# A change to a kernel

A Trainium2 kernel in Tile. Each change is traced through the code before it is run; then its result is given, and at the end why.

## The inputs

From the reference program:

~~~python
kernel_name = 'mk_gnn_resnorm_d4_gnn_r8_44db38'
~~~

The reference program's inputs, by name, type and shape:

~~~text
x: float32 [6250, 128]
src: int32 [100000]
dst: int32 [100000]
edge_attr_128: float32 [100000, 128]
edge_type_3: int32 [100000]
edge_weight: float32 [100000]
L0_gnn_u: float32 [64, 128]
L0_gnn_W0: float32 [128, 384]
L0_gnn_b0: float32 [128]
L0_gnn_W1: float32 [128, 128]
L0_gnn_b1: float32 [128]
L0_gnn_W2: float32 [128, 128]
L0_gnn_b2: float32 [128]
L0_gnn_g0: float32 [128]
L0_gnn_bt0: float32 [128]
L0_gnn_g1: float32 [128]
L0_gnn_bt1: float32 [128]
L0_gnn_g2: float32 [128]
L0_gnn_bt2: float32 [128]
L1_gnn_W: float32 [128, 128]
L1_gnn_b: float32 [128]
L2_gnn_Wmsg: float32 [3, 256, 128]
L2_gnn_bmsg: float32 [3, 128]
L2_gnn_Wupd: float32 [256, 128]
L2_gnn_bupd: float32 [128]
L2_gnn_gamma: float32 [128]
L2_gnn_beta: float32 [128]
L3_gnn_W: float32 [128, 128]
L3_gnn_b: float32 [128]
L3_gnn_gamma: float32 [128]
L3_gnn_beta: float32 [128]
~~~

## The kernel

This version passes the check below. Parts that the changes do not touch are left out, as marked.

~~~python
import math
from contextlib import ExitStack
import concourse.bass as bass
import concourse.tile as tile
from concourse import mybir
from concourse._compat import with_exitstack
from concourse.masks import make_identity
F32 = mybir.dt.float32
F16 = mybir.dt.float16
BF16 = mybir.dt.bfloat16
I32 = mybir.dt.int32
AF = mybir.ActivationFunctionType
OP = mybir.AluOpType
AX = mybir.AxisListType
N, E, D = 6250, 100000, 128
NW = 49
NP = NW * 128
NB = 13
CH = E // 128
ET = E - CH * 128
UN = 11
EPS = 1e-5
NBD, CB, NCH = 23, 34, 782
LROW = 2304
NG = 10
LEAD = 3
NLEV = 17
NST = 12
X1, X2, X3 = 3072, 2048, 2816
TW = 640.0
SX = 1024.0
SY = 256.0
SWT = 4096.0
SA = 64.0
KGROUPS = [[0], [1, 2], [3, 4], [5]]
WB, RINGS = 4, ((8, 7, 14), (6, 6, 12))
PACE, PACEA, PSTART = 1.4, 0.08, 7
DF, SF, YB, PRE = (1.2, 0.93, 1.2), 1.0, 4, 20
BA = 6
NOSYNC = mybir.DependencyInfo(mybir.DependencyClass.NoSync, mybir.DependencyReason.DATA)
def quant(q, sg):
    q = min(max(q, 0.0), 1.0)
    return N * q * q + sg * 2.0 * N * q * math.sqrt(q * (1.0 - q) / E)
def window(c0, c1, sg=6.0, pad=3):
    lo = int(math.floor(quant(128.0 * c0 / E, -sg))) - pad
    hi = int(math.ceil(quant(128.0 * c1 / E, sg))) + pad + 1
    return max(lo, 0), min(hi, NP)
WIN = [window(c, c + 1) for c in range(NCH)]
WINB = [window(CB * b, CB * b + CB, 5.0) for b in range(NBD)]
def cols(x, k):
    return min(512, x - 512 * k)
def blocks(x):
    return (x + 511) // 512
def pairs(x, k):
    r = []
    for b in range(NBD):
        x0, x1 = max(WINB[b][0], 512 * k), min(WINB[b][1], 512 * k + 512, x)
        if x0 < x1:
            r.append((b, x0, x1))
    return r
def bands(x):
    return max(b for b in range(NBD) if WINB[b][0] < x) + 1
B1, B2, B3 = bands(X1), bands(X2), bands(X3)
def spans(ks):
    span = {}
    for k in ks:
# ... lines 67 to 85 left out
class Gnn:
    def __init__(self, ctx, tc, a, out):
        self.ctx, self.tc, self.nc, self.a, self.out = ctx, tc, tc.nc, a, out
        self.const = ctx.enter_context(tc.tile_pool(name="const", bufs=1))
        self.dram = ctx.enter_context(tc.tile_pool(name="dram", bufs=1, space=bass.MemoryType.DRAM))
    def setup(self):
        nc, tc, a = self.nc, self.tc, self.a
        c = self.const
        self.ident = c.tile([128, 128], F32, name="ident")
        make_identity(nc, self.ident)
    def load_weights(self, wt):
# ... lines 97 to 104 left out
        def brow(name, src):
            return load(name, bass.AP(tensor=src.tensor, offset=src.offset, ap=[[0, 128], [1, 128]]), [128, 128])
# ... lines 107 to 124 left out
    def prepare_weights(self, tile):
        nc, a, c, wt = self.nc, self.a, self.const, self.wt
        def tr(name, src, pool=c):
            p = tile()
            nc.tensor.transpose(p, src, self.ident)
# ... lines 130 to 144 left out
        for t in range(3):
            for k, dst in ((0, self.m2[:, t, :]), (1, self.p2[:, 1 + t, :])):
# ... lines 147 to 149 left out
                nc.scalar.copy(dst, p)
# ... lines 151 to 164 left out
        nc.vector.tensor_scalar(row[:, 0:512], lo, 2048.0, None, op0=OP.mult)
# ... lines 166 to 179 left out
    def load_x(self, pool):
        nc, a = self.nc, self.a
        self.xn = pool.tile([128, NW, 128], F32, name="xn")
        nc.vector.memset(self.xn[:, NW - 1, :], 0.0)
        nc.scalar.dma_start(self.xn[:, 0:NW - 1, :], a["x"][0:128 * (NW - 1)].rearrange("(w p) d -> p w d", p=128))
        nc.scalar.dma_start(self.xn[0:N - 128 * (NW - 1), NW - 1, :], a["x"][128 * (NW - 1):N])
    def x_block(self, wk, b, bufs=2):
        nc, a = self.nc, self.a
        k = min(4, NW - 4 * b)
        t = wk.tile([128, 4, 128], F32, name="xb", bufs=bufs)
        if b < NB - 1:
            nc.sync.dma_start(t, self.rows_ap(a["x"], b, k))
        else:
            nc.vector.memset(t[:, 0, :], 0.0)
            nc.sync.dma_start(t[0:N - 512 * b, 0, :], a["x"][512 * b:N])
        return t[:, 0:k, :]
    def transpose_block(self, ps, wk, b, bufs=2, x=None):
        nc = self.nc
        k = min(4, NW - 4 * b)
        if x is None:
            x = self.xn[:, 4 * b:4 * b + k, :]
        p = ps.tile([128, 512], F32, name="xtr", bufs=1)
        for j in range(k):
            nc.tensor.transpose(p[:, 128 * j:128 * j + 128], x[:, j, :], self.ident)
        t = wk.tile([128, 512], F32, name="xt", bufs=bufs)
        nc.scalar.copy(t[:, 0:128 * k], p[:, 0:128 * k])
        return t
    def bcast(self, p, col, b):
        for j in range(min(4, NW - 4 * b)):
            self.nc.tensor.transpose(p[:, 128 * j:128 * j + 128],
                                     col[:, 4 * b + j:4 * b + j + 1].to_broadcast([128, 128]), self.ident)
    def rsqrt(self, wk, r, v):
        nc = self.nc
        f = v.shape[1]
        t = wk.tile([128, 4, 4], F32, name="rsq", bufs=6)
        i, h, b = t[:, 0, 0:f].bitcast(I32), t[:, 1, 0:f], t[:, 2, 0:f]
        nc.vector.tensor_scalar(h, v, EPS, None, op0=OP.add)
        nc.vector.tensor_scalar(i, h.bitcast(I32), 1, None, op0=OP.arith_shift_right)
        nc.vector.tensor_scalar(r.bitcast(I32), i, -1.0, 1597463007.0, op0=OP.mult, op1=OP.add)
        for _ in range(3):
# ... lines 220 to 226 stand in the diff
        for j in range(k):
            nc.vector.bn_stats(s[:, j, :], y[:, j, :])
        for j in range(k):
            nc.vector.bn_aggr(mv[:, j, :], s[:, j, :])
        r = wk.tile([128, 4], F32, name="lnr", bufs=6)
        if table:
            nc.vector.tensor_scalar(r[:, 0:k], mv[:, 0:k, 1], EPS, None, op0=OP.add)
            nc.scalar.activation(r[:, 0:k], r[:, 0:k], AF.Sqrt)
            nc.vector.reciprocal(r[:, 0:k], r[:, 0:k])
        else:
            self.rsqrt(wk, r[:, 0:k], mv[:, 0:k, 1])
# ... lines 238 to 244 stand in the diff
                                        op0=OP.subtract, op1=OP.mult)
    def rows_ap(self, d, b, k):
        return d[512 * b:512 * b + 128 * k].rearrange("(j p) d -> p j d", p=128)
    def stats_block(self, wk, b):
        nc = self.nc
        k = min(4, NW - 4 * b)
        s = slice(4 * b, 4 * b + k)
        st, f3 = self.st[:, s], self.f3[:, s]
        nc.vector.tensor_scalar(st[:, :, 5], st[:, :, 0], 1.0, None, op0=OP.max)
        nc.vector.tensor_copy(st[:, :, 11], st[:, :, 5])
        nc.vector.tensor_scalar(st[:, :, 10], st[:, :, 5], SX, None, op0=OP.mult)
        nc.vector.reciprocal(st[:, :, 5], st[:, :, 5])
        nc.vector.tensor_mul(f3, st[:, :, 1:4], st[:, :, 5:6].to_broadcast([128, k, 3]))
        nc.vector.tensor_scalar(st[:, :, 6], st[:, :, 4], 1.0, None, op0=OP.add)
        m = wk.tile([128, 2, 4], F32, name="dm")
        nc.vector.tensor_scalar(m[:, 0, :k], st[:, :, 6], 0.0, None, op0=OP.is_gt)
        nc.vector.tensor_scalar(m[:, 1, :k], m[:, 0, :k], -1.0, 1.0, op0=OP.mult, op1=OP.add)
        nc.vector.tensor_mul(st[:, :, 6], st[:, :, 6], m[:, 0, :k])
        nc.vector.tensor_add(st[:, :, 6], st[:, :, 6], m[:, 1, :k])
        nc.scalar.activation(st[:, :, 6], st[:, :, 6], AF.Sqrt)
        nc.vector.reciprocal(st[:, :, 6], st[:, :, 6])
        nc.vector.tensor_mul(st[:, :, 6], st[:, :, 6], m[:, 0, :k])
        nc.vector.tensor_scalar(st[:, :, 8], st[:, :, 5], 1.0 / SX, None, op0=OP.mult)
        nc.vector.tensor_scalar(st[:, :, 9], st[:, :, 5], 1.0 / SY, None, op0=OP.mult)
        nc.vector.tensor_scalar(st[:, :, 7], st[:, :, 6], SX, None, op0=OP.mult)
    def self_l1(self, wk, b, acc, cd):
        nc = self.nc
        k = min(4, NW - 4 * b)
        x = self.xn[:, 4 * b:4 * b + k, :]
        for j in range(k):
            xs = wk.tile([128, 128], F32, name="n1x")
            nc.scalar.activation(xs, x[:, j, :], AF.Copy, scale=self.st[:, 4 * b + j, cd:cd + 1])
            nc.tensor.matmul(acc[:, 128 * j:128 * j + 128], xs, self.ident, start=False, stop=False,
                             skip_group_check=True)
    def node_l1(self, ps, wk, b, acc, cs):
        nc = self.nc
        k = min(4, NW - 4 * b)
        x = self.xn[:, 4 * b:4 * b + k, :]
# ... lines 283 to 288 left out
        for j in range(k):
            nc.vector.scalar_tensor_tensor(y[:, j, :], q[:, j, :], self.st[:, 4 * b + j, cs:cs + 1], self.l1b,
                                           op0=OP.mult, op1=OP.add)
        nc.vector.scalar_tensor_tensor(y[:, 0:k], y[:, 0:k], 0.0, x, op0=OP.max, op1=OP.add)
        self.ln(wk, x, y, k, act=True)
    def self_l2(self, ps, wk, b, xt):
# ... lines 295 to 297 left out
        for j in range(k):
# ... lines 299 to 302 left out
            for t in range(3):
                nc.vector.scalar_tensor_tensor(y[:, j, :], p[:, 1 + t, :], self.f3[:, 4 * b + j, t:t + 1],
                                               y[:, j, :], op0=OP.mult, op1=OP.add)
        return y
    def node_l2(self, ps, wk, b, q, sc, y):
        nc = self.nc
        k = min(4, NW - 4 * b)
        for j in range(k):
            nc.vector.scalar_tensor_tensor(y[:, j, :], q[:, j, :], self.st[:, 4 * b + j, sc:sc + 1], y[:, j, :],
                                           op0=OP.mult, op1=OP.add)
        self.ln(wk, y, y, k, act=True, table=False)
        gb = self.l2gam[:, None, :].to_broadcast([128, k, 128])
        bb = self.l2bet[:, None, :].to_broadcast([128, k, 128])
        nc.vector.tensor_mul(y[:, 0:k], y[:, 0:k], gb)
        nc.vector.tensor_add(y[:, 0:k], y[:, 0:k], bb)
        nc.scalar.activation(y[:, 0:k], y[:, 0:k], AF.Gelu)
        xb = self.xn[:, 4 * b:4 * b + k, :]
        nc.vector.scalar_tensor_tensor(y[:, 0:k], xb, 2.0, y[:, 0:k], op0=OP.mult, op1=OP.add)
        self.ln(wk, xb, y, k, act=True, table=False)
    def turn(self, ps, wk, b, agg):
        q = ps.tile([128, 4, 128], F32, name="n2q", bufs=1)
        for j in range(min(4, NW - 4 * b)):
            self.nc.tensor.transpose(q[:, j, :], agg[:, 128 * j:128 * j + 128], self.ident)
        return q
    def dinv_row(self, ps, wk, scale=1.0):
        nc = self.nc
        p = ps.tile([128, 512], F32, name="xtr", bufs=1)
        nc.tensor.transpose(p[0:NW, 0:128], self.st[:, :, 6], self.ident)
        t = wk.tile([NW, 128], F32, name="dvt", bufs=1)
        nc.scalar.activation(t, p[0:NW, 0:128], AF.Copy, scale=scale)
        nc.sync.dma_start(self.dvd.rearrange("o (w p) -> (o w) p", p=128), t)
    def store_x3(self, z, b, k, d, c):
        nc = self.nc
        for j in range(k):
            nc.scalar.activation(z[:, j, :], self.xn[:, 4 * b + j, :], AF.Copy, scale=self.st[:, 4 * b + j, c:c + 1])
        nc.sync.dma_start(self.rows_ap(d, b, k), z[:, 0:k])
    def node_l3(self, ps, wk, b, agg, h):
        nc = self.nc
        w = min(512, NP - 512 * b)
        z = wk.tile([128, 512], F32, name="n3z")
        dv = wk.tile([128, 512], F32, name="n3dv")
        nc.sync.dma_start(dv[:, :w], bass.AP(tensor=self.dvd.tensor, offset=self.dvd.offset + 512 * b, ap=[[0, 128], [1, w]]))
        nc.vector.tensor_mul(z[:, :w], agg[:, :w], dv[:, :w])
        p = ps.tile([128, 512], F32, name="n3", bufs=1)
        nc.tensor.matmul(p[:, :w], self.l3w, z[:, :w], start=True, stop=True)
# ... lines 348 to 354 stand in the diff
                    nc.sync.dma_start(self.rows_ap(self.out, b, k), self.xn[:, 4 * b:4 * b + k, :])
                else:
                    nc.sync.dma_start(self.out[512 * b:N], self.xn[0:N - 512 * b, 4 * b, :])
            self.bn_out(ps, wk, h, sc, done)
    def token(self, i):
        self.tok.append(i.ins)
    def pace(self, i, act=False):
        tok = self.atok if act else self.tok
        k = int((PACEA if act else PACE) * self.npace[act]) + (4 if act else 26) * PSTART
        self.npace[act] += 1
        if k < len(tok):
            self.tc.add_manual_dep(i.ins, tok[k].name, NOSYNC, reason="pace")
    def check(self, wk, v, bound, op):
        nc = self.nc
        p, f = v.shape
        t = wk.tile([128, 128], F32, name="ck")
        if isinstance(bound, float):
            nc.vector.tensor_scalar(t[:p, :f], v, bound, None, op0=op)
        else:
            nc.vector.tensor_tensor(t[:p, :f], v, bound, op=op)
        self.flag(t[:p, :f])
    def flag(self, v):
        p = v.shape[0]
        self.nc.vector.tensor_reduce(self.bad[:p, self.nbad:self.nbad + 1], v, axis=AX.X, op=OP.max)
        self.nbad += 1
    def front(self, sc):
        nc, tc, a, c = self.nc, self.tc, self.a, self.fc
        ident = self.ident
        self.idh = sc.tile([128, 128], F16, name="idh")
        nc.vector.tensor_copy(self.idh, ident)
        pi = c.tile([128, 3], I32, name="pi")
        nc.gpsimd.iota(pi[:, 0:1], pattern=[[0, 1]], base=0, channel_multiplier=1)
        nc.vector.tensor_scalar(pi[:, 1:2], pi[:, 0:1], 4, None, op0=OP.arith_shift_right)
        nc.vector.tensor_scalar(pi[:, 2:3], pi[:, 0:1], 15, None, op0=OP.bitwise_and)
        pf = c.tile([128, 3], F32, name="pf")
        nc.vector.tensor_copy(pf, pi)
        nc.vector.tensor_scalar(pf[:, 1:2], pf[:, 1:2], 1.0, None, op0=OP.add)
        nc.vector.tensor_scalar(pf[:, 2:3], pf[:, 2:3], 128.0, None, op0=OP.mult)
        self.io = c.tile([128, 648], F16, name="io")
        nc.gpsimd.iota(self.io, pattern=[[1, 648]], base=0, channel_multiplier=0, allow_small_or_imprecise_dtypes=True)
        self.iop = c.tile([128, 648, 2], F16, name="iop")
        nc.vector.tensor_copy(self.iop, self.io[:, :, None].to_broadcast([128, 648, 2]))
        self.iof = c.tile([128, 176], F32, name="iof")
        nc.vector.tensor_copy(self.iof, self.io[:, 0:176])
        self.U = sc.tile([128, 128], F16, name="U")
        nc.vector.tensor_scalar(self.U, self.io[:, 0:128], pf[:, 0:1], None, op0=OP.is_gt)
        self.sel = sc.tile([128, 67], F16, name="sel")
# ... lines 402 to 409 left out
        self.wsb = sc.tile([NW, 1], F32, name="wsb")
        nc.vector.tensor_scalar(self.wsb, pf[0:NW, 0:1], float(LROW), None, op0=OP.mult)
# ... lines 412 to 417 left out
        self.ws = sc.tile([128, NCH], F16, name="ws")
        self.V = sc.tile([128, NCH // 2, 2, 2], F16, name="V")
        self.VD = sc.tile([128, B1 * CB // 2, 3, 2], F16, name="VD")
        self.spill = {n: self.dram.tile([128, NCH, k], dt, name="sp" + n) for n, k, dt in SPILL}
        k1i = sc.tile([128, 3, CB], I32, name="k1i")
        nc.gpsimd.iota(k1i, pattern=[[0, 3], [8, CB]], base=0, channel_multiplier=0)
        self.k1 = sc.tile([128, 3 * CB], F32, name="k1")
        nc.vector.tensor_scalar(self.k1, k1i.rearrange("p a b -> p (a b)"), pf[:, 1:2], None, op0=OP.add)
# ... lines 426 to 428 left out
    def front_group(self, g, wk, ps):
        nc, a = self.nc, self.a
        ident, pf = self.ident, self.pf
# ... lines 432 to 437 left out
        nc.sync.dma_start(win[:, :, 0:R], bass.AP(tensor=a["const"].tensor, offset=a["const"].offset + 3 * NCH + r0,
# ... lines 439 to 444 left out
        for dst, nm in ((t[:, 0, :], "src"), (t[:, 1, :], "dst"), (t[:, 2, :], "edge_type_3"), (wf, "edge_weight")):
            nc.sync.dma_start(dst[:full], a[nm][r0 * 128:(r0 + full) * 128].rearrange("(r p) -> r p", p=128))
            if g == 7:
                nc.sync.dma_start(dst[full:R, 0:ET], a[nm][(r0 + full) * 128:E].rearrange("(r p) -> r p", p=ET))
# ... lines 449 to 452 left out
        nc.vector.scalar_tensor_tensor(f[:R, 5], f[:R, 2], float(NP), f[:R, 0], op0=OP.mult, op1=OP.add)
        pa = ps.tile([128, 512], F32, name="fr", bufs=1)
        pb = ps.tile([128, 512], F32, name="bk", bufs=1)
        def tr(p, q, src):
            o = p[:, 102 * q:102 * q + R]
            nc.tensor.transpose(o, src, ident[:R, :R])
# ... lines 459 to 466 left out
        nc.vector.tensor_scalar(Vv[:, 1], pr(tp), pf[:, 2:3], None, op0=OP.add)
# ... lines 468 to 480 left out
        nc.scalar.activation(one["wt"][:, 0:R], pw, AF.Copy, scale=SA)
        nc.scalar.activation(sta[:, 0:R, 3], pw, AF.Copy, scale=SWT)
        nc.vector.scalar_tensor_tensor(sta[:, 0:R, 4], pw, SWT, sta[:, 0:R, 3], op0=OP.mult, op1=OP.subtract)
        for n, k, dt in SPILL:
            nc.sync.dma_start(self.spill[n][:, sl, :], o[n][:, 0:R, :])
        if nd > 0:
            Dv = self.VD.rearrange("p c v i -> p v c i")[:, :, r0 // 2:(r0 + nd) // 2, :]
            nc.vector.tensor_scalar(db[:, :nd], db[:, :nd], 0.0, TW - 1.0, op0=OP.max, op1=OP.min)
            nc.vector.scalar_tensor_tensor(Dv[:, 0], pr(ty[:, :nd]), TW, pr(db[:, :nd]), op0=OP.mult, op1=OP.add)
            nc.vector.tensor_scalar(Dv[:, 0], Dv[:, 0], 1.0, None, op0=OP.add)
            nc.scalar.copy(Dv[:, 1], pr(sta[:, 0:nd, 3]))
            nc.scalar.copy(Dv[:, 2], pr(sta[:, 0:nd, 4]))
    def sort_to(self, n, w, ps):
        while self.nsort < n:
# ... lines 495 to 498 left out
            if self.pend is not None:
# ... lines 500 to 502 left out
    def sort_front(self, b, w, ps):
# ... lines 504 to 525 left out
        nc.vector.scalar_tensor_tensor(ixf, self.base[:, b:b + 1], float(LROW - 128), self.wsb, op0=OP.min, op1=OP.add)
# ... lines 527 to 529 left out
        for q in range(4):
            k = min(5, 17 - 5 * q)
            S = ps.tile([128, 5, NW, 2], F32, name="S")
            nc.tensor.matmul(S[:, 0:k], self.U, oh[:, 5 * q:5 * q + k], start=True, stop=False, skip_group_check=True)
            for j in range(2 * k):
                nc.tensor.matmul(S[:, j // 2, :, j % 2], self.idh[0:CB, 10 * q + j:10 * q + j + 1].to_broadcast([CB, 128]), Cs, start=False,
                                 stop=(j == 2 * k - 1), skip_group_check=True)
# ... lines 537 to 543 left out
    def sort_back(self, b, w, ps, oh, sl, ix):
# ... lines 545 to 547 left out
        for h0 in range(0, CB // 2, 6):
# ... lines 549 to 554 left out
            for v in range(NV):
                src = self.V[:, :, v] if v < 2 else self.VD[:, :, v - 2]
                self.token(nc.vector.tensor_tensor(pv[:, 0:n, v], oh[:, h0:h1],
                                                   src[:, 17 * b + h0:17 * b + h1, None, :].to_broadcast([128, n, NW, 2]),
                                                   op=OP.mult))
# ... lines 560 to 564 left out
        if b < B1:
# ... lines 566 to 574 left out
            nc.vector.scalar_tensor_tensor(cl[:, 1, 0:NW], gt[:, 2], -TW, cs[:, 2], op0=OP.mult, op1=OP.add)
            if b < B2:
                nc.vector.scalar_tensor_tensor(gt[:, 2], cs[:, 2], 0.0, gt[:, 0], op0=OP.is_gt, op1=OP.subtract)
                nc.vector.tensor_sub(gt[:, 3], gt[:, 0], gt[:, 1])
                nc.vector.scalar_tensor_tensor(self.celle[:, b, 0:NW], gt[:, 3], 65536.0, gt[:, 2], op0=OP.mult, op1=OP.add)
# ... lines 580 to 582 left out
        nc.vector.tensor_scalar(L[:, 0], cs[:, 0], 0.0, float(4352 * 128 * b), op0=OP.is_gt, op1=OP.mult)
        nc.vector.scalar_tensor_tensor(L[:, 1], cs[:, 0], 2048.0, cs[:, 1], op0=OP.mult, op1=OP.add)
        self.token(nc.vector.tensor_add(L[:, 0], L[:, 0], L[:, 1]))
        lp = ce[:, 256:384]
        nc.tensor.transpose(lp[0:NW, 0:128], L[:, 0], self.ident)
        li = w.tile([NW, 128], I32, name="li")
        self.token(nc.vector.tensor_copy(li, lp[0:NW, 0:128]))
        nc.gpsimd.indirect_dma_start(out=self.lst, out_offset=bass.IndirectOffsetOnAxis(ap=ix[:, 0:1], axis=0),
                                     in_=li, in_offset=None)
    def load_level(self, r, w, ps, w48=None):
        nc = self.nc
        n = NW - 1 if w48 is None else w48
        li = w.tile([NW, 128], I32, name="lvi", bufs=3)
        if w48 is None:
# ... lines 597 to 604 left out
        nc.tensor.transpose(p[:, 0:n], lf[0:n], self.ident[0:n, 0:n])
# ... lines 606 to 610 left out
        nc.vector.tensor_scalar(f[:, 0:n], Li[:, 1, 0:n], 0.0, 1000.0, op0=OP.is_equal, op1=OP.mult)
        ei = self.eix[:, :, r] if w48 is None else self.eix[:, NW - 1, r:r + n]
        sl = self.slv[:, 0:NW - 1, r] if w48 is None else self.slv[:, NW - 1, r:r + n]
        nc.vector.tensor_add(sl, f[:, 0:n], Li[:, 2, 0:n])
        nc.vector.tensor_scalar(ei[:, 0:n], Li[:, 1, 0:n], -16.0, 0.0, op0=OP.add, op1=OP.max)
    def l0_group(self, first_group, rs, wss, w, ps, after=None):
        nc, a = self.nc, self.a
        for t0 in range(0, len(wss), 3):
# ... lines 619 to 621 left out
            for j in range(k):
                ws = wss[t0 + j]
                oh = {}
                for q in range(0, len(rs), 4):
# ... lines 626 to 633 left out
                    for i in range(n):
# ... lines 635 to 637 left out
                        nc.gpsimd.indirect_dma_start(out=g[:, 0:128], out_offset=None, in_=a["edge_attr_128"],
                                                     in_offset=bass.IndirectOffsetOnAxis(ap=self.eix[:, ws, r:r + 1], axis=0))
                        nc.tensor.matmul(acc[:, j, 0:129], o[:, i // 2, :, i % 2], g[:, 0:129], start=first, stop=(r == rs[-1]),
                                         skip_group_check=True)
# ... lines 642 to 647 left out
            if after is not None:
                after(wss[t0] + k)
    def l0(self, xs, srt, h1, wt):
        nc, tc = self.nc, self.tc
        with tc.tile_pool(name="gat", bufs=2) as w, ExitStack() as pst:
            self.accp = pst.enter_context(tc.tile_pool(name="accp", bufs=2, space=bass.MemoryType.PSUM))
            ps = srt.enter_context(tc.tile_pool(name="srp", bufs=2, space=bass.MemoryType.PSUM))
            sw = srt.enter_context(tc.tile_pool(name="srt", bufs=2, side="right"))
# ... lines 656 to 658 left out
            for rs, last in GROUPS:
# ... lines 660 to 671 left out
                if self.nsort == NBD + 1 and srt is not None:
                    srt.close()
                    srt = None
                    ps = pst.enter_context(tc.tile_pool(name="srq", bufs=2, space=bass.MemoryType.PSUM))
                    self.hl1 = h1.enter_context(tc.tile_pool(name="hl1p", bufs=1, side="right")).tile(
                        [128, NW, 2, 128], F16, name="hl1")
                    self.bw.append(xs.enter_context(tc.tile_pool(name="bx", bufs=1, side="right")))
                    mp = pst.enter_context(tc.tile_pool(name="n0a", bufs=1, space=bass.MemoryType.PSUM))
                    mw = xs.enter_context(tc.tile_pool(name="n0v", bufs=2, side="right"))
# ... lines 681 to 684 left out
                seen.add(last)
# ... lines 686 to 688 left out
    def open_l1(self, h1):
        hp = h1.enter_context(self.tc.tile_pool(name="lists", bufs=1, side="right"))
# ... lines 691 to 694 left out
    def window_checks(self, wk):
# ... lines 696 to 701 left out
        for c0 in range(0, NCH, 196):
            n = min(196, NCH - c0)
            win = wk.tile([128, 3, 196], F32, name="wn", bufs=1)
            nc.sync.dma_start(win[:, :, 0:n], bass.AP(tensor=a["const"].tensor, offset=a["const"].offset + c0,
                                                      ap=[[0, 128], [NCH, 3], [1, n]]))
            full = min(n, CH - c0)
            def inside(v, p, lo, hi, nd):
# ... lines 709 to 712 left out
                if lo is None:
# ... lines 714 to 724 left out
    def mlp_first(self, n, ps, wk):
        nc, S, h = self.nc, self.S, self.flat
        while self.nmlp < NB and n >= (min(NW, 4 * self.nmlp + 4) if self.nmlp < NB - 1 else NW - 1):
# ... lines 728 to 736 left out
            for j in range(k):
                v = wk.tile([128, 128], F32, name="ve", bufs=2)
                nc.scalar.activation(v, S[:, 4 * b + j, 0:128], AF.Copy, scale=rc[:, j:j + 1])
                nc.tensor.transpose(p[:, 128 * j:128 * j + 128], v, self.ident)
# ... lines 741 to 744 left out
        nc = self.nc
        w = min(512, NP - 512 * b)
        p = ps.tile([128, 512], F32, name="n0", bufs=1)
        nc.tensor.matmul(p[:, :w], self.w0a, xt[:, :w], start=True, stop=False)
        nc.tensor.matmul(p[:, :w], self.w0b, vt[:, :w], start=False, stop=True)
        self.mlp_relu(b, h, p, self.b0, 0)
    def mlp_relu(self, b, h, p, bias, l):
        nc = self.nc
        n0, n1 = 512 * b, min(NP, 512 * b + 512)
        nc.scalar.activation(h[:, n0:n1], p[:, 0:n1 - n0], AF.Relu, bias=bias)
        nc.vector.bn_stats(self.bns[l][:, b, :], h[:, n0:min(N, n1)])
    def bn_scale(self, wk, s, g, bt):
        nc = self.nc
        mv = wk.tile([128, 2], F32, name="bnm")
        nc.vector.bn_aggr(mv, s)
        sc = wk.tile([128, 2], F32, name="bnc")
        nc.vector.tensor_scalar(sc[:, 0:1], mv[:, 1:2], EPS, None, op0=OP.add)
        nc.scalar.activation(sc[:, 0:1], sc[:, 0:1], AF.Sqrt)
        nc.vector.reciprocal(sc[:, 0:1], sc[:, 0:1])
        nc.vector.tensor_mul(sc[:, 0:1], sc[:, 0:1], g)
        nc.vector.tensor_mul(sc[:, 1:2], mv[:, 0:1], sc[:, 0:1])
        nc.vector.tensor_sub(sc[:, 1:2], bt, sc[:, 1:2])
        return sc
    def mlp_rest(self, h, done, xsrc=None):
        nc, tc = self.nc, self.tc
        with tc.tile_pool(name="n0p", bufs=2, space=bass.MemoryType.PSUM) as ps, tc.tile_pool(name="n0w", bufs=2) as wk:
            for l in range(2):
                sc = self.bn_scale(wk, self.bns[l], self.l0g[l], self.l0t[l])
                ws = wk.tile([128, 128], F32, name="n0ws", bufs=1)
                nc.vector.tensor_scalar(ws, self.w12[l], sc[:, 0:1], None, op0=OP.mult)
                p = ps.tile([128, 512], F32, name="n0", bufs=3)
                nc.tensor.matmul(p[:, 0:1], self.w12[l], sc[:, 1:2], start=True, stop=True)
                bi = wk.tile([128, 1], F32, name="n0bi")
                nc.vector.tensor_add(bi, p[:, 0:1], self.l0b[l + 1])
                for b in range(NB):
                    w = min(512, NP - 512 * b)
                    p = ps.tile([128, 512], F32, name="n0", bufs=3)
                    nc.tensor.matmul(p[:, :w], ws, h[:, 512 * b:512 * b + w], start=True, stop=True)
                    self.mlp_relu(b, h, p, bi, l + 1)
            sc = self.bn_scale(wk, self.bns[2], self.l0g[2], self.l0t[2])
            self.bn_out(ps, wk, h, sc, done, xsrc)
    def bn_out(self, ps, wk, h, sc, done, xsrc=None):
# ... lines 787 to 807 stand in the diff
    def build(self):
        nc, tc = self.nc, self.tc
        H = WB // 2
        flip = 0
        for ks in KGROUPS:
            specs = [("t", X1, F16, self.at), ("e", X2, I32, self.ae), ("w", X3, F32, self.aw)]
            span = spans(ks)
            for w0 in range(0, NW, WB):
                wn = min(WB, NW - w0)
                w2 = (wn + 1) // 2
                wk, ps = self.bw[flip % 2 if ks[0] else 0], self.bp
                nh, ne, nw = RINGS[flip % 2 if ks[0] else 0]
                flip += 1
                def pv(x):
                    return x[:, w0:w0 + 2 * w2].rearrange("p (a i) -> p a i", i=2)
                rhs, hot, lhs = {}, {}, {}
                r, off = wk.tile([128, H, RC, 2], F16, name="br", bufs=1), 0
                for b, (x0, x1) in span.items():
                    n, l0 = x1 - x0, WINB[b][0]
                    rhs[b] = r[:, 0:w2, off:off + n]
                    off += n
                    self.pace(nc.vector.tensor_tensor(
                        rhs[b], self.iop[:, None, x0 - l0 + 1:x1 - l0 + 1, :].to_broadcast([128, w2, n, 2]),
                        pv(self.cell[:, b, 1])[:, :, None, :].to_broadcast([128, w2, n, 2]), op=OP.is_equal))
                    hot[b] = wk.tile([128, H, 128, 2], F16, name="bh", bufs=nh)
                    self.pace(nc.vector.tensor_tensor(
                        hot[b][:, 0:w2], self.iop[:, None, 0:128, :].to_broadcast([128, w2, 128, 2]),
                        pv(self.cell[:, b, 0])[:, :, None, :].to_broadcast([128, w2, 128, 2]), op=OP.is_equal))
                for nm, nb, dt, dst in specs:
                    for b in span:
                        if not any(b == q for k in ks if k < blocks(nb) for q, _, _ in pairs(nb, k)):
                            continue
                        lhs[nm, b] = []
                        for m in self.masks(nm, b):
                            l = hot[b]
                            if m is not None:
                                l = wk.tile([128, H, 128, 2], BF16 if nm == "e" else F16, name="bl" + nm,
                                            bufs=ne if nm == "e" else nw)
                                if nm == "w" and b < BA:
                                    for j in range(wn):
                                        self.pace(nc.scalar.activation(l[:, j // 2, :, j % 2], hot[b][:, j // 2, :, j % 2],
                                                                       AF.Copy, scale=m[:, w0 + j:w0 + j + 1]), True)
                                else:
                                    self.pace(nc.vector.tensor_tensor(l[:, 0:w2], hot[b][:, 0:w2],
                                                                      pv(m)[:, :, None, :].to_broadcast([128, w2, 128, 2]),
                                                                      op=OP.mult))
                            lhs[nm, b].append(l)
                    for k in ks:
# ... lines 856 to 859 left out
                        for j in range(wn):
# ... lines 861 to 865 left out
                            for i, (b, x0, x1, l) in enumerate(todo):
                                o = x0 - span[b][0]
                                nc.tensor.matmul(p[:, x0 - 512 * k:x1 - 512 * k], l[:, j // 2, :, j % 2],
                                                 rhs[b][:, j // 2, o:o + x1 - x0, j % 2], start=(i == 0),
                                                 stop=(i == len(todo) - 1), skip_group_check=True)
                            nc.scalar.activation(stage[:, j % J, 0:nco], p[:, 0:nco], AF.Copy,
                                                 scale=SA / SWT if nm == "w" else 1.0)
                            if j % J == J - 1 or j == wn - 1:
                                j0 = j - j % J
                                nc.sync.dma_start(dst[k][:, w0 + j0:w0 + j + 1, :], stage[:, 0:j + 1 - j0, 0:nco])
# ... lines 876 to 881 left out
    def stats(self, ps, wk, b):
        nc = self.nc
        sta = ps.tile([128, 512], F32, name="lsta", bufs=1)
        nc.tensor.matmul(sta, self.zero16[:, 0:128], self.zero16, start=True, stop=False, skip_group_check=True)
        cs = [c for c in range(NCH) if touch(c, b)]
        for i in range(0, len(cs), 2):
            for c, o in zip(cs[i:i + 2], self.hot2(wk, cs[i:i + 2], "o2h")):
                lo, hi = WIN[c]
                x0, x1 = max(lo, 512 * b), min(hi, 512 * b + 512)
                if x0 < x1:
                    nc.tensor.matmul(sta[0:5, x0 - 512 * b:x1 - 512 * b], self.sta[:, c, :], o[:, x0 - lo:x1 - lo],
                                     start=False, stop=False, skip_group_check=True)
            yield 1
        self.take_stats(ps, wk, b, sta)
    def hot2(self, wk, cs, name="o2"):
# ... lines 897 to 903 left out
    def layer(self, l):
        nc, tc = self.nc, self.tc
        ix = self.yix if l == 2 else self.six
        table = {1: self.t1d, 2: self.t2d, 3: self.t3d}[l]
# ... lines 908 to 911 left out
        with tc.tile_pool(name="lw", bufs=2, reuse_waits="tile") as wk, \
                tc.tile_pool(name="lp", bufs=1, space=bass.MemoryType.PSUM, reuse_waits="tile") as ps:
            if l == 3:
                h = self.hl2.rearrange("p a b c -> p (a b c)").bitcast(F32)
                ida = wk.tile([128, 128], F16, name="ida", bufs=1)
                nc.vector.tensor_scalar(ida, self.ident, SA, None, op0=OP.mult)
# ... lines 918 to 920 left out
            def bank(b):
                if b not in acc:
                    acc[b] = ps.tile([128, 512], F32, name="lacc" if tails[b] else "ld", bufs=3 if l > 1 and tails[b] else 2)
                    if tails[b] or l == 1:
                        nc.tensor.matmul(acc[b], zero[:, 0:128], zero, start=True, stop=False, skip_group_check=True)
                    if l == 3:
                        for j in range(min(4, NW - 4 * b)):
                            for p in range(2):
                                nc.tensor.matmul(acc[b][:, 128 * j:128 * j + 128], self.hl1[:, 4 * b + j, p, :], ida,
                                                 start=not tails[b] and j == 0 and p == 0, stop=False, skip_group_check=True)
# ... lines 931 to 933 left out
            def add_self(b):
                added.add(b)
                self.self_l1(wk, b, acc[b], 10)
            def all_stats():
                for b in order:
                    yield from self.stats(ps, wk, b)
                    known.add(b)
# ... lines 941 to 947 left out
            def finish(b, q=None):
# ... lines 949 to 958 left out
                else:
                    if q is None:
# ... lines 961 to 969 left out
            def dense(b):
# ... lines 971 to 976 left out
                for w0 in range(0, NW, WG):
# ... lines 978 to 985 left out
                    elif l == 1:
# ... lines 987 to 991 left out
                    for j in range(WG):
                        ws = w0 + j
                        if l == 3:
# ... lines 995 to 998 left out
                            for p, m in ((0, th), (1, th), (0, tl)):
                                nc.tensor.matmul(A[:, 0:n], self.hl1[:, ws, p, :], m[:, 0:n],
                                                 start=False, stop=False, skip_group_check=True)
                        elif l == 1:
                            for p in range(2):
                                nc.tensor.matmul(A[:, 0:n], self.hl1[:, ws, p, :], t[:, j, 0:n],
                                                 start=False, stop=False, skip_group_check=True)
# ... lines 1006 to 1012 left out
                if l == 2:
                    sv = []
                    for v in range(3):
                        sv.append(wk.tile([128, 512], F32, name="sv", bufs=3))
                        nc.scalar.activation(sv[v][:, 0:n], S[v][:, 0:n], AF.Copy, scale=SY / SX * (1.0 if v == 0 else 2.0 ** 24))
                    if tails[b]:
                        for v in range(3):
                            nc.tensor.matmul(bank(b)[:, 0:n], self.ms[:, v, :], sv[v][:, 0:n], start=False, stop=False,
                                             skip_group_check=True)
# ... lines 1022 to 1027 left out
                dfin.add(b)
# ... lines 1029 to 1033 left out
            done = 0
# ... lines 1035 to 1042 left out
            for i, c in enumerate(range(c0, NCH)):
# ... lines 1044 to 1048 left out
                nc.gpsimd.indirect_dma_start(out=g, out_offset=None, in_=table,
                                             in_offset=bass.IndirectOffsetOnAxis(ap=ix[:, c:c + 1], axis=0))
# ... lines 1051 to 1055 left out
                else:
                    o = wk.tile([128, 256], F32, name="to3", bufs=4)
                    nc.vector.tensor_scalar(o[:, 0:hi - lo], self.iof[:, 0:hi - lo], self.dl[:, c:c + 1],
                                            self.wt[:, c:c + 1], op0=OP.is_equal, op1=OP.mult)
                    parts = [g]
                for b in range(max(lo, X // 512 * 512) // 512, (hi - 1) // 512 + 1):
                    x0, x1 = max(lo, 512 * b, X), min(hi, 512 * b + 512)
                    for part in parts:
                        if x0 < x1:
                            nc.tensor.matmul(bank(b)[:, x0 - 512 * b:x1 - 512 * b], part, o[:, x0 - lo:x1 - lo],
                                             start=False, stop=False, skip_group_check=True)
                while done * nt * DF[l - 1] < (i + 1) * steps:
                    k = next(gen, None)
                    if k is None:
                        break
                    done += k
                while l == 1 and nst * nt * SF < (i + 1) * npairs and next(sgen, None) is not None:
# ... lines 1073 to 1083 left out
            if l == 1:
                self.dinv_row(ps, wk, 1.0 / (SX * SA))
# ... lines 1086 to 1088 left out
    def take_stats(self, ps, wk, b, sta):
# ... lines 1090 to 1094 left out
        for j in range(k):
            nc.tensor.transpose(p[:, j, 0:5], t[0:5, 128 * j:128 * j + 128], self.ident[0:5, 0:5])
# ... lines 1097 to 1103 left out
        nc.vector.tensor_scalar(s[:, :, 4], s[:, :, 4], 1.0 / SWT, None, op0=OP.mult)
        self.stats_block(wk, b)
    def y_block(self, ps, wk, b):
# ... lines 1107 to 1110 left out
        for j in range(k):
# ... lines 1112 to 1115 left out
            nc.scalar.activation(t[:, :, 0, :], p, AF.Copy, scale=SY)
            nc.vector.scalar_tensor_tensor(t[:, :, 1, :], p, SY, t[:, :, 0, :], op0=OP.mult, op1=OP.subtract)
            nc.sync.dma_start(self.t2d.rearrange("(t n) d -> n t d", t=3)[n0:n0 + 128],
                              t.rearrange("p t h d -> p t (h d)"))
    def fast(self):
# ... lines 1121 to 1128 left out
        with tc.tile_pool(name="fc", bufs=1) as self.fc:
# ... lines 1130 to 1132 left out
            self.xn = self.flat.rearrange("p (w d) -> p w d", d=128)
            srt = ExitStack()
            wt = srt.enter_context(tc.tile_pool(name="wtmp", bufs=1, side="right"))
            self.front(srt.enter_context(tc.tile_pool(name="sc", bufs=1, side="right")))
            h1 = ExitStack()
            xs = ExitStack()
            with tc.tile_pool(name="l0s", bufs=1) as sp, tc.tile_pool(name="bst", bufs=2) as self.bst, \
                    tc.tile_pool(name="bw", bufs=1) as bw, \
                    tc.tile_pool(name="bp", bufs=2, space=bass.MemoryType.PSUM) as self.bp:
# ... lines 1142 to 1161 left out
            with h1, tc.tile_pool(name="hp", bufs=1) as self.hp:
# ... lines 1163 to 1167 left out
                if self.stop:
                    for b in range(NB):
                        if b < NB - 1:
                            nc.sync.dma_start(self.rows_ap(self.out, b, 4), self.xn[:, 4 * b:4 * b + 4, :])
                        else:
                            nc.sync.dma_start(self.out[512 * b:N], self.xn[0:N - 512 * b, 4 * b, :])
    def guard(self):
        nc, tc = self.nc, self.tc
        with tc.tile_pool(name="gdp", bufs=1, space=bass.MemoryType.PSUM) as ps, tc.tile_pool(name="gdw", bufs=1) as wk:
# ... lines 1177 to 1199 left out
    def gen_agg(self, dst, M, seg, lhs, nper=1):
        nc, tc = self.nc, self.tc
        HB = 7
        with tc.tile_pool(name="gc", bufs=1) as gc, tc.tile_pool(name="gk", bufs=2) as gk, \
                tc.tile_pool(name="gp", bufs=1, space=bass.MemoryType.PSUM) as gp:
# ... lines 1205 to 1207 left out
            for half in range(2):
# ... lines 1209 to 1214 left out
                for b in range(nb):
                    nc.tensor.matmul(acc[:, b, :], zero[:, 0:128], zero, start=True, stop=False, skip_group_check=True)
                def body(e0, rows, per):
                    sg = gk.tile([128, UN], I32, name="gsg")
                    nc.sync.dma_start(sg[:rows, :per], seg[bass.ds(e0, rows * per)].rearrange("(p u) -> p u", u=per))
# ... lines 1220 to 1222 left out
                    for u in range(per):
# ... lines 1224 to 1226 left out
                        for b in range(nb):
                            nc.tensor.matmul(acc[:M, b, :], l, oh[:rows, 512 * b:512 * b + 512],
                                             start=False, stop=False, skip_group_check=True)
# ... lines 1230 to 1232 left out
                for b in range(nb):
                    w = min(512, NP - n0 - 512 * b)
                    nc.scalar.copy(dst[:M, n0 + 512 * b:n0 + 512 * b + w], acc[:M, b, :w])
    def lhs_rows(self, src):
        nc = self.nc
        def f(gk, e0, rows, per):
            t = gk.tile([128, UN, 128], F32, name="grow")
            nc.sync.dma_start(t[:rows, :per, :], src[bass.ds(e0, rows * per)].rearrange("(p u) d -> p u d", u=per))
# ... lines 1241 to 1249 left out
    def ld(self, gk, name, src, e0, rows, per, dt):
        t = gk.tile([128, UN], dt, name=name)
        self.nc.sync.dma_start(t[:rows, :per], src[bass.ds(e0, rows * per)].rearrange("(p u) -> p u", u=per))
# ... lines 1253 to 1267 left out
    def lhs_gather(self, table, typed=False, weighted=False):
        nc, a = self.nc, self.a
        def f(gk, e0, rows, per):
            ix = self.ld(gk, "gix", a["src"], e0, rows, per, I32)
            if typed:
# ... lines 1273 to 1277 left out
                nc.vector.scalar_tensor_tensor(ix[:rows, :per], tf[:rows, 0, :per], float(NP), tf[:rows, 1, :per],
                                               op0=OP.mult, op1=OP.add)
# ... lines 1280 to 1282 left out
            def get(u):
                nc.gpsimd.indirect_dma_start(out=t[:rows, u, :], out_offset=None, in_=table,
                                             in_offset=bass.IndirectOffsetOnAxis(ap=ix[:rows, u:u + 1], axis=0))
                if weighted:
                    nc.vector.tensor_scalar(t[:rows, u, :], t[:rows, u, :], w[:rows, u:u + 1], None, op0=OP.mult)
# ... lines 1288 to 1290 left out
    def general(self):
# ... lines 1292 to 1295 left out
        with tc.tile_pool(name="gagg", bufs=1) as ga:
            agg = ga.tile([128, NP], F32, name="agg")
            self.load_x(ga)
            self.gen_agg(agg, 5, a["dst"], self.lhs_stats())
            self.rows_to_cols(agg, 5, 0)
            with tc.tile_pool(name="gsw", bufs=2) as wk:
                for b in range(NB):
                    self.stats_block(wk, b)
                with tc.tile_pool(name="gdr", bufs=1, space=bass.MemoryType.PSUM) as ps:
# ... lines 1305 to 1312 left out
            with tc.tile_pool(name="gnh", bufs=1) as hp:
                h = hp.tile([128, NP], F32, name="h0")
                with tc.tile_pool(name="gnp", bufs=2, space=bass.MemoryType.PSUM) as ps, tc.tile_pool(name="gnw", bufs=2) as wk:
# ... lines 1316 to 1321 left out
                self.mlp_rest(h, lambda wk, b, k: nc.sync.dma_start(self.rows_ap(self.x1d, b, k), self.xn[:, 4 * b:4 * b + k, :]))
            self.gen_agg(agg, 128, a["dst"], self.lhs_gather(self.x1d))
            with tc.tile_pool(name="gnp", bufs=2, space=bass.MemoryType.PSUM) as ps, tc.tile_pool(name="gnw", bufs=2) as wk:
                for b in range(NB):
                    acc = ps.tile([128, 512], F32, name="gac")
                    nc.tensor.matmul(acc[:, 0:blk(b).shape[1]], self.ident, blk(b), start=True, stop=False, skip_group_check=True)
# ... lines 1328 to 1338 left out
            self.gen_agg(agg, 128, a["dst"], self.lhs_gather(self.y2d, typed=True))
            with tc.tile_pool(name="gnp", bufs=2, space=bass.MemoryType.PSUM) as ps, tc.tile_pool(name="gnw", bufs=2) as wk:
# ... lines 1341 to 1345 left out
            self.gen_agg(agg, 128, a["dst"], self.lhs_gather(self.x3d, weighted=True))
            with tc.tile_pool(name="gnh", bufs=1) as hp:
                h = hp.tile([128, NP], F32, name="h3")
                with tc.tile_pool(name="gnp", bufs=2, space=bass.MemoryType.PSUM) as ps, tc.tile_pool(name="gnw", bufs=2) as wk:
                    for b in range(NB):
# ... lines 1351 to 1353 left out
                        for j in range(k):
                            nc.scalar.activation(z[:, j, :], self.xn[:, 4 * b + j, :], AF.Copy,
                                                 scale=self.st[:, 4 * b + j, 6:7])
                            nc.tensor.transpose(p[:, 128 * j:128 * j + 128], z[:, j, :], self.ident)
# ... lines 1358 to 1361 left out
    def rows_to_cols(self, agg, m, c0):
        nc = self.nc
        with self.tc.tile_pool(name="rtc", bufs=2, space=bass.MemoryType.PSUM) as ps:
            for w in range(NW):
                p = ps.tile([128, 512], F32, name="rc")
                nc.tensor.transpose(p[:, 0:m], agg[0:m, 128 * w:128 * w + 128], self.ident[0:m, 0:m])
                nc.vector.tensor_copy(self.st[:, w, c0:c0 + m], p[:, 0:m])
@with_exitstack
def kernel_body(ctx: ExitStack, tc: tile.TileContext, a: dict, out: bass.AP, mode="both"):
# ... lines 1371 to 1378 left out
    if mode == "general":
        wt = ctx.enter_context(tc.tile_pool(name="wtmp", bufs=1))
        g.load_weights(wt)
        with tc.tile_pool(name="wps", bufs=2, space=bass.MemoryType.PSUM) as ps:
            g.prepare_weights(lambda: ps.tile([128, 128], F32, name="wtr"))
        g.general()
    elif mode == "both":
        with tc.If(g.guard() > 0):
            g.general()
_INS = ['x', 'src', 'dst', 'edge_attr_128', 'edge_type_3', 'edge_weight', 'L0_gnn_u', 'L0_gnn_W0', 'L0_gnn_b0',
# ... lines 1389 to 1420 left out
~~~

## The check

Each version is built for the chip and then run in the instruction-level simulator with its race detector on. The run must end, and the outputs must be finite and agree with the reference within bounds. A version can fail by a data race, a semaphore race, a deadlock, NaN or inf, wrong values, a read of memory that it has not written, or a refusal by the build. The simulator fills memory that was never written with NaN and refuses most reads of bytes that still belong to an earlier tile. Tile gives a tile its slot at its first write; tiles of one tag take their slots in the order in which the code first writes them, while other ready work may be reordered; a deadlock over slots is found when the kernel is built.

## Change 1, to the kernel above

~~~diff
--- before.py
+++ after.py
@@ -220,7 +220,7 @@
             nc.vector.tensor_mul(b, r, r)
             nc.vector.scalar_tensor_tensor(b, b, -0.5, h, op0=OP.mult, op1=OP.mult)
             nc.vector.scalar_tensor_tensor(r, b, 1.5, r, op0=OP.add, op1=OP.mult)
-    def ln(self, wk, dst, y, k, act=False, table=True):
+    def ln(self, wk, dst, y, k, act=False, table=True, pool=0):
         nc = self.nc
         s = wk.tile([128, 4, 6], F32, name="lns", bufs=6)
         mv = wk.tile([128, 4, 2], F32, name="lnm", bufs=6)
@@ -238,7 +238,9 @@
         if act:
             nc.vector.scalar_tensor_tensor(mv[:, 0:k, 0], mv[:, 0:k, 0], -1.0, r[:, 0:k], op0=OP.mult, op1=OP.mult)
         for j in range(k):
-            if act:
+            if j >= k - pool:
+                nc.gpsimd.tensor_scalar(dst[:, j, :], y[:, j, :], r[:, j:j + 1], mv[:, j, 0:1], op0=OP.mult, op1=OP.add)
+            elif act:
                 nc.scalar.activation(dst[:, j, :], y[:, j, :], AF.Identity, bias=mv[:, j, 0:1], scale=r[:, j:j + 1])
             else:
                 nc.vector.tensor_scalar(dst[:, j, :], y[:, j, :], mv[:, j, 0:1], r[:, j:j + 1],
@@ -348,7 +350,8 @@
         self.mlp_relu(b, h, p, self.l3b, 3)
     def finish_l3(self, h):
         nc, tc = self.nc, self.tc
-        with tc.tile_pool(name="f3p", bufs=2, space=bass.MemoryType.PSUM) as ps, tc.tile_pool(name="f3w", bufs=2) as wk:
+        with tc.tile_pool(name="f3p", bufs=2, space=bass.MemoryType.PSUM, reuse_waits="tile") as ps, \
+                tc.tile_pool(name="f3w", bufs=2, reuse_waits="tile") as wk:
             sc = self.bn_scale(wk, self.bns[3], self.l3g, self.l3t)
             def done(wk, b, k):
                 if b < NB - 1:
@@ -787,21 +790,25 @@
         nc = self.nc
         for b in range(NB):
             k = min(4, NW - 4 * b)
-            z = wk.tile([128, 512], F32, name="bnz", bufs=3)
+            z = wk.tile([128, 512], F32, name="bnz", bufs=4)
             nc.scalar.activation(z[:, 0:128 * k], h[:, 512 * b:512 * b + 128 * k], AF.Identity, bias=sc[:, 1:2], scale=sc[:, 0:1])
-            p = ps.tile([128, 4, 128], F32, name="fbp", bufs=3)
+            p = ps.tile([128, 4, 128], F32, name="fbp", bufs=3 if xsrc else 7)
+            xo = self.xn[:, 4 * b:4 * b + k, :]
+            x = xsrc(wk, b) if xsrc else xo
+            nc.tensor.matmul(p[:, 0:k, :], self.ident, x, start=True, stop=False, skip_group_check=True)
             for j in range(k):
-                nc.tensor.transpose(p[:, j, :], z[:, 128 * j:128 * j + 128], self.ident)
-            y = wk.tile([128, 4, 128], F32, name="fby", bufs=3)
-            xo = self.xn[:, 4 * b:4 * b + k, :]
-            nc.vector.tensor_add(y[:, 0:k], p[:, 0:k], xsrc(wk, b) if xsrc else xo)
-            self.ln(wk, xo, y, k, act=True)
+                nc.tensor.matmul(p[:, j, :], z[:, 128 * j:128 * j + 128], self.ident, start=False, stop=(j == k - 1),
+                                 skip_group_check=True)
+            self.ln(wk, xo, p, k, act=True, pool=2 if k == 4 else 0)
             done(wk, b, k)
     def store_hl(self, hl, d, b, k):
         nc = self.nc
         x = self.xn[:, 4 * b:4 * b + k, :]
         t = hl[:, 4 * b:4 * b + k]
-        nc.scalar.activation(t[:, :, 0, :], x, AF.Copy, scale=SX)
+        if d is not None:
+            nc.gpsimd.tensor_scalar(t[:, :, 0, :], x, SX, None, op0=OP.mult)
+        else:
+            nc.scalar.activation(t[:, :, 0, :], x, AF.Copy, scale=SX)
         nc.vector.scalar_tensor_tensor(t[:, :, 1, :], x, SX, t[:, :, 0, :], op0=OP.mult, op1=OP.subtract)
         if d is not None:
             nc.sync.dma_start(self.rows_ap(d, b, k), t.rearrange("p j h d -> p j (h d)"))
~~~

### Trace

1. The hunks, in order.
 - `ln` gains `pool=0`.
 - In the loop of `ln`, a new first branch sends indices `j >= k - pool` to `nc.gpsimd.tensor_scalar`. It reads `y[:, j, :]`, `r` and `mv`, and writes `dst[:, j, :]`.
 - `finish_l3` gives its pools `f3p` (PSUM) and `f3w` the argument `reuse_waits="tile"`.
 - `bn_out` takes `bnz` from 3 to 4 slots and `fbp` from 3 to `3 if xsrc else 7`. The SBUF tile `fby` goes. An identity matmul of x into `p` opens a group, and the z transposes become accumulating matmuls. `ln` now gets `p` with `pool=2 if k == 4 else 0`.
 - `store_hl` computes the high half on GpSimd when `d is not None`.

2. The `ln` signature. The printed callers `node_l1` and `node_l2` do not pass `pool`, so it is 0 there. The test `j >= k - 0` is false for every j in range(k), and those callers keep their old path. Only `bn_out` passes a nonzero value.

3. The new branch, run by hand. In `bn_out`, `k = min(4, NW - 4 * b)` with NW = 49. For b = 0, k = 4 and pool = 2: j = 0 and 1 go to `nc.scalar.activation`, j = 2 and 3 go to `nc.gpsimd.tensor_scalar`. For b = 6 the result is the same. For b = 12, k = 1 and pool = 0, so j = 0 goes to ScalarE. The GpSimd branch is therefore taken 24 times in each `bn_out` call.
 Is the arithmetic the same as the ScalarE form? With `act=True` the line above sets `mv[:, :, 0]` to -mean * r. The new form is y * r + mv, and Identity with scale r and bias mv is the same number. The value is right, and the branch sits before `elif act`, where `mv` already has the sign it needs.

4. Where do the operands of that instruction live? `dst` is `xo = self.xn[:, 4 * b:4 * b + k, :]`, in SBUF. `r` is `wk.tile([128, 4], F32, name="lnr", bufs=6)` and `mv` is `lnm`, both from `wk`, an SBUF pool in `finish_l3` and in `mlp_rest`. `y` is the third positional argument, and the call now reads `self.ln(wk, xo, p, k, act=True, pool=2 if k == 4 else 0)`. So `y` is `p`, made by `p = ps.tile([128, 4, 128], F32, name="fbp", ...)`. That `ps` is `f3p` or `n0p`, and both are opened with `space=bass.MemoryType.PSUM`.
 Thus `nc.gpsimd.tensor_scalar(dst[:, j, :], y[:, j, :], ...)` has a PSUM input. The Trainium skill's PSUM page gives GpSimd neither a read nor a write port to PSUM, and says any GpSimd op with a PSUM operand fails the back end's verifier. The op is written on `nc.gpsimd`, not on `nc.any`, so no engine choice can move it elsewhere. Before the change `y` was the SBUF tile `fby`, whose removal is what puts the PSUM address in front of GpSimd. Nothing in the branch copies `p` to SBUF first. This is an illegal operand at b = 0, j = 2, independent of schedule.

5. The `reuse_waits` hunk. The printed `layer` opens its pools with the same argument, so the name exists. It concerns waits where memory is reused; no access is added. The printed lines give no more than that about its meaning, and the fault of step 4 does not depend on it.

6. PSUM room in `bn_out`. One `fbp` tile is 4 * 128 * 4 = 2048 bytes per partition, one bank. In `finish_l3` the only printed tag in `f3p` is `fbp`, so it asks for 7 of 8 banks.
 What of the other caller? `mlp_rest` opens `n0p` and makes `n0` with `bufs=3`, `[128, 512]` F32, one bank each: 3 banks. It then calls `self.bn_out(ps, wk, h, sc, done, xsrc)` in that same pool. In `general` the call is `self.mlp_rest(h, lambda wk, b, k: ...)`, with no `xsrc`, so `fbp` takes 7. The sum is 3 + 7 = 10 banks, against 8. Under the default `mode="both"` that path is traced inside `with tc.If(g.guard() > 0): g.general()`. With the old 3 + 3 = 6 it fitted. This is a second refusal, for space. The fast path's call to `mlp_rest` is in lines left out; with an `xsrc` it would remain at 3 + 3.

7. The accumulation itself. The first matmul, with `start=True`, writes `p[:, 0:k, :]`: 512 columns for k = 4, 128 for k = 1, one bank in either case. It gives ident.T @ x = x. Each following matmul has lhsT = z block (features by nodes) and rhs = ident, giving z.T in node rows, added because the bits of those columns were set by the first. For k = 1, j = 0 both opens on 128 columns and stops on them. No other group opens in that bank while `p` is live. `bn_stats` then reads `p[:, j, :]` on VectorE, a single PSUM input, which is legal. The sum equals the old `tensor_add`.

8. In-place order: the identity matmul reads `xo`, and `ln` later writes `xo`. Both accesses are to `xn` tiles that Tile tracks, and the writes depend on `p`, hence on the matmul having completed. No hazard comes from this.
 Pad rows at b = 12: a NaN in one node row of x would now spread through the contraction. `load_x` has `nc.vector.memset(self.xn[:, NW - 1, :], 0.0)` and `x_block` has `nc.vector.memset(t[:, 0, :], 0.0)`, so those printed sources are finite.

9. `store_hl`. `x` is a slice of `xn` in SBUF. `t` is a slice of `hl`: the printed `hl1` is a float16 `[128, NW, 2, 128]` tile in an SBUF pool. `SX` is an immediate. The next instruction, `nc.vector.scalar_tensor_tensor`, reads `t[:, :, 0, :]` on another engine, and Tile supplies that dependency. The same product is rounded to float16 as before. This GpSimd instruction has no PSUM operand, so it stands.

10. Weighing. Two build-time faults were found: the GpSimd read of the PSUM tile `p` for j = 2 and 3 in the first twelve blocks, and the ten banks asked of pool `n0p` on the general path. The first holds in every `bn_out` call, and the second wherever `general` is built. Neither depends on a schedule, and both come before any instruction could run, so value or race questions are not reached. The forecast is a refusal by the build, most plainly for `nc.gpsimd.tensor_scalar` with `y` in PSUM.

Verdict before the run: the build refuses it (chance of passing: 2 in 100).

### Result

The version was refused by the build.

~~~text
ValueError: I-20728 (InstTensorScalarPtr): ins[0], tensor 'fbp_20703', is in PSUM, which the Pool engine (nc.gpsimd) cannot read or write, and the compiler refuses it. Issue this instruction on nc.vector or nc.scalar, or give it a tensor in SBUF
  line 1168, in fast: self.mlp_rest(self.flat, lambda wk, b, k: self.store_hl(self.hl1, self.t1d, b, k), self.x_block)
  line 788, in mlp_rest: self.bn_out(ps, wk, h, sc, done, xsrc)
  line 802, in bn_out: self.ln(wk, xo, p, k, act=True, pool=2 if k == 4 else 0)
  line 242, in ln: nc.gpsimd.tensor_scalar(dst[:, j, :], y[:, j, :], r[:, j:j + 1], mv[:, j, 0:1], op0=OP.mult, op1=OP.add)
~~~

## Trying a fix

Step 4 found the refusal: operand `ins[0]`, tensor `fbp_20703`, is `p`, read at line 242 in `ln` on the Pool engine. This repair takes an engine with a PSUM port that still spares ScalarE: `nc.vector`. Step 6's ten banks on the general path need mending too.

~~~diff
--- before.py
+++ after.py
@@ -240,5 +240,5 @@
         for j in range(k):
             if j >= k - pool:
-                nc.gpsimd.tensor_scalar(dst[:, j, :], y[:, j, :], r[:, j:j + 1], mv[:, j, 0:1], op0=OP.mult, op1=OP.add)
+                nc.vector.tensor_scalar(dst[:, j, :], y[:, j, :], r[:, j:j + 1], mv[:, j, 0:1], op0=OP.mult, op1=OP.add)
             elif act:
                 nc.scalar.activation(dst[:, j, :], y[:, j, :], AF.Identity, bias=mv[:, j, 0:1], scale=r[:, j:j + 1])
@@ -359,5 +359,5 @@
                 else:
                     nc.sync.dma_start(self.out[512 * b:N], self.xn[0:N - 512 * b, 4 * b, :])
-            self.bn_out(ps, wk, h, sc, done)
+            self.bn_out(ps, wk, h, sc, done, nb=7)
     def token(self, i):
         self.tok.append(i.ins)
@@ -787,5 +787,5 @@
             sc = self.bn_scale(wk, self.bns[2], self.l0g[2], self.l0t[2])
             self.bn_out(ps, wk, h, sc, done, xsrc)
-    def bn_out(self, ps, wk, h, sc, done, xsrc=None):
+    def bn_out(self, ps, wk, h, sc, done, xsrc=None, nb=3):
         nc = self.nc
         for b in range(NB):
@@ -793,5 +793,5 @@
             z = wk.tile([128, 512], F32, name="bnz", bufs=4)
             nc.scalar.activation(z[:, 0:128 * k], h[:, 512 * b:512 * b + 128 * k], AF.Identity, bias=sc[:, 1:2], scale=sc[:, 0:1])
-            p = ps.tile([128, 4, 128], F32, name="fbp", bufs=3 if xsrc else 7)
+            p = ps.tile([128, 4, 128], F32, name="fbp", bufs=nb)
             xo = self.xn[:, 4 * b:4 * b + k, :]
             x = xsrc(wk, b) if xsrc else xo
~~~

VectorE may take `p` as its one PSUM tensor input; `r` and `mv` are [P, 1] scalars in SBUF, so the product and sum stay the same. `mlp_rest` now asks 3 + 3 = 6 banks on both paths, and `finish_l3` keeps 7 of 8. The risk left is a PSUM pool still open around `finish_l3` in left-out lines, or a fault in the accumulating group or the GpSimd line of `store_hl`. A pass is likely. Chance of passing: 82 in 100.

The patched version passed the check.

The run confirms that the patched version builds and passes the check; it was not run on a chip. The patch cures the fault: `p` is now read on `nc.vector`. It gives up the GpSimd share of `ln`, so VectorE carries those 24 passes per `bn_out` call. Copying the slices of `p` to SBUF first would have kept GpSimd. No run tested the `nb` hunks alone, so the need for them rests on step 6's count.

## Why change 1 failed

The deciding rule comes from the message, and the Trainium skill's PSUM page agrees: GpSimd cannot access PSUM, while VectorE may take one tensor input from it. Before the change `bn_out` gave `ln` the SBUF tile `fby`, and `ln` had no GpSimd branch, so no instruction in it could break the rule.

On a chip. The build refuses this version, so no program exists and nothing reaches a chip.

The trace in hindsight. Step 4 decided it, and its operand is the one refused.

Step 8 is too wide: "the identity matmul reads `xo`". In the refused call `xsrc` is `self.x_block`, so x is the `xb` tile; its words hold only where `xsrc` is absent.

Step 6 left the fast call open as left-out lines; the message prints it with `self.x_block`, hence 3 + 3 = 6 banks there. Its second fault, 3 + 7 = 10 banks in `general`, follows from the code, but no run showed it: the first build reported only the Pool read, and the patched version asks for 3 `fbp` slots in `mlp_rest`.

Step 7 errs in saying that for k = 1 "j = 0 both opens on 128 columns and stops on them": the identity matmul of x opens the group with `start=True`, and the j = 0 matmul has `start=False` and only stops it.

To carry over. When a change feeds a helper a PSUM tile where it had an SBUF one, check the engine of every instruction in the helper that reads it, since `nc.gpsimd` may not. When a slot count depends on an optional argument, add up the PSUM banks for each caller.
